# A change to a kernel

A Trainium2 kernel in raw Bass. Each change is traced through the code before it is run; then its result is given, and at the end why.

## The inputs

From the reference program:

~~~python
kernel_name = 'mk_cond_resid_d4_seqx_r4_557a2e'
~~~

The reference program's inputs, by name, type and shape:

~~~text
x: float32 [8, 256, 256]
itok_B_0_2: int32 [8]
fside_Bx8_0: float32 [8, 8]
condB_sharedgateprob: float32 [8]
itok_B_0_8: int32 [8]
itok_B_0_7: int32 [8]
L0_cond_expert_wi: float32 [4, 256, 1024]
L0_cond_expert_wo: float32 [4, 1024, 256]
L0_cond_share_wi: float32 [3, 256, 1024]
L0_cond_share_wo: float32 [3, 1024, 256]
L0_cond_gate_vecs: float32 [3, 4]
L0_cond_gate_w1: float32 [1024, 256]
L0_cond_gate_w2: float32 [256, 4]
L1_cond_Wg: float32 [8, 256, 1024]
L1_cond_Wu: float32 [8, 256, 1024]
L1_cond_Wd: float32 [8, 1024, 256]
L1_cond_Sg: float32 [256, 1024]
L1_cond_Su: float32 [256, 1024]
L1_cond_Sd: float32 [1024, 256]
L2_cond_W1: float32 [10, 256, 64]
L2_cond_b1: float32 [10, 64]
L2_cond_W2: float32 [10, 64, 256]
L2_cond_b2: float32 [10, 256]
L2_cond_gamma: float32 [10, 256]
L2_cond_beta: float32 [10, 256]
L3_cond_weight: float32 [8, 256, 256]
L3_cond_bias: float32 [8, 256]
~~~

## The kernel

This version passes the check below. Parts that the changes do not touch are left out, as marked.

~~~python
import math
import concourse.bass as bass
from concourse import mybir
from contextlib import ExitStack
B, S, D, F = 8, 256, 256, 1024
P = 128
DT = D // P
FT = F // P
MEAN_ROWS = 8
NB = 4
BLK = B * S // NB
NSH = 3
NE1 = 9
A2 = 64
# ... lines 15 to 25 left out
LAST_JOBS = [(0, BLK), (BLK, BLK), (2 * BLK, BLK), (3 * BLK, S), (3 * BLK + S, S)]
# ... lines 27 to 57 left out
AT = {k: c for c, k in enumerate(STREAM)}
def build(nc, xT_d, sh_d, ex_d, l1_d, types_d, types_row_d, gvec_d, gw1_d, gw2_d, prob_d, sgate_d, w1_d, w2_d, b1_d, cols_d, w3_d, bias_d, ident_d, out_d):
# ... lines 60 to 63 left out
    def place(name, shape, dt, over=None, skip=0):
        n = size[dt]
        for s in shape[1:]:
            n *= s
        if over is None:
            at = top[0]
            top[0] += (n + 31) // 32 * 32
        else:
            at = where[over] + skip
        where[name] = at
        return nc.alloc_sbuf_tensor_at(name, shape, dt, offset=at)
    where = {}
    W = place("weights", [P, 6, 2, FT * D], f32r)
    raw = place("raw", [P, RAW, CH], f32)
# ... lines 78 to 83 left out
    gw1 = place("gate_w1", [P, 8, D], f32)
    hid = place("hidden", [P, 2, 2, BLK], f32r)
    gw2 = place("gate_w2", [P, 2, 4], f32)
    ones = place("ones", [P, P], f32)
# ... lines 88 to 115 left out
    gu = [place(f"gate_up{s}", [P, 2, 2, 7 * P], f32r, over="weights", skip=16 * K1 + SLOT * s) for s in range(PAIRS)]
    dn = [place(f"down{s}", [P, 2, 2, D], f32r, over="weights", skip=16 * K1 + SLOT * s + 14 * K1) for s in range(PAIRS)]
    xs = [place(f"x_sum_tiles{j}", [P, 4, BLK], f32, over=f"x_sums{j}", skip=8 * K1) for j in range(2)]
    ws = [place(f"weight_sums{s}", [P, 2, 7 * P], f32, over=f"gate_up{s}", skip=7 * K1) for s in range(PAIRS)]
    cg = place("gate_tile", [P, 3, BLK], f32, over="weights", skip=88 * K1)
    agu = [place(f"shared_up{r}", [P, 2, 2, 7 * P], f32r, over="weights", skip=(16 + 14 * r) * K1) for r in range(2)]
    aws = [place(f"shared_sums_up{r}", [P, 2, 7 * P], f32, over=f"shared_up{r}", skip=7 * K1) for r in range(2)]
    adn = [place(f"shared_down{r}", [P, 2, 2, D], f32r, over="weights", skip=(44 + 4 * r) * K1) for r in range(4)]
    axt = [place("shared_x_sums0", [P, 2, 4, BLK], f32r, over="expert_in"),
           place("shared_x_sums1", [P, 2, 4, BLK], f32r, over="weights")]
    axs = [place(f"shared_x_sum_tiles{r}", [P, 4, BLK], f32, over="weights", skip=8 * r * K1) for r in range(2)]
    alo = place("shared_lo", [P, 4, BLK], f32r, over="gate_w1")
    acc1 = place("shared_block1", [P, NSH, DT, BLK], f32, over="weights", skip=60 * K1)
    acc0 = place("shared_block0", [P, DT, BLK], f32, over="weights", skip=72 * K1)
    acc2 = place("shared_block2", [P, NSH, DT, BLK], f32, over="weights", skip=76 * K1)
# ... lines 131 to 135 left out
    gul = [place(f"last_gate_up{s}", [P, 2, 2, 4 * P], f32r, over="weights", skip=(16 + 8 * s) * K1) for s in range(PAIRS)]
    dnl = [place(f"last_down{s}", [P, 2, 2, D], f32r, over="weights", skip=(48 + 4 * s) * K1) for s in range(PAIRS)]
    ostage = place("out_stage", [P, 2, 4, D], f32, over="weights", skip=8 * K1)
    w3 = [place(f"l3_w{b}", [P, 2, DT * D], f32r, over="weights", skip=(4 * b if b < 2 else 64 + 4 * (b - 2)) * K1)
          for b in range(B)]
    w2 = [place(f"l2_w2_{b}", [2 * A2, 2, D], f32r, over=where_in, skip=2 * K1 * at)
          for b, (where_in, at) in enumerate([("hidden", 2), ("hidden", 3), ("expert_in", 2), ("expert_in", 3),
                                              ("weights", 46), ("weights", 47), ("expert_out", 2), ("expert_out", 3)])]
    biasb = place("l3_bias", [P, B, D], f32, over="shared_sums")
    diag = place("rstd_diag", [P, 4, P], f32, over="shared_sums", skip=4 * B * D)
    ident = place("ident", [P, P], f32, over="shared_sums", skip=4 * B * D + 16 * P)
    small = 4 * B * D + 20 * P
    cols = place("l2_cols", [P, B, 6], f32, over="shared_sums", skip=small)
    b1 = place("l2_b1", [A2, B], f32, over="shared_sums", skip=small + 192)
    var = place("variance", [P, 4], f32, over="shared_sums", skip=small + 224)
    rstd = place("rstd", [P, 4], f32, over="shared_sums", skip=small + 256)
    b2c = place("b2_centered", [P, B, DT], f32, over="shared_sums", skip=small + 288)
    b2s = place("b2_sum", [P, B], f32, over="shared_sums", skip=small + 352)
    w2s = place("w2_sum", [2 * A2, 1], f32, over="shared_sums", skip=small + 384)
    pick = place("pick_rows", [P, 1], f32, over="shared_sums", skip=small + 416)
    w1m = place("l2_w1_mean", [P, B, 2, DT, A2 + MEAN_ROWS], f32r, over="shared_sums", skip=11264)
# ... lines 157 to 164 stand in the diff
            return ctx.enter_context(nc.psum_tensor(name, [P, n, 512], f32))
        def sem(name):
            return ctx.enter_context(nc.semaphore(name))
        up_ps = bank("up", 4)
        sums = [bank("sum0", 2), bank("sum1", 2)]
        unit_ps = [sums[0], sums[0], sums[0], up_ps[:, 2:4], sums[0]]
        raw_full = [sem(f"raw_full{i}") for i in range(RAW)]
        warm = sem("warm")
        first_x, first_w = sem("first_x"), [sem("first_w0"), sem("first_w1")]
        first_hi, first_lo = sem("first_hi"), sem("first_lo")
        x_in = [sem(f"x_in{b}") for b in range(NB)]
        xin_hi, xin_lo = sem("x_in_hi"), sem("x_in_lo")
        sh_a, sh_b = [sem("shared_a0"), sem("shared_a1")], [sem("shared_b0"), sem("shared_b1")]
        sh_q, sh_c = [sem("shared_copied0"), sem("shared_copied1")], [sem("shared_tiles0"), sem("shared_tiles1")]
        sh_hi, sh_lo, sh_down = ([sem(f"{n}{d}") for d in range(4)] for n in ("shared_hi", "shared_lo", "shared_down_done"))
        sh_taken, sh_sum = sem("shared_taken"), sem("shared_w_sums")
        pl_up, pl_hi, pl_lo, pl_down = sem("plain_up"), sem("plain_hi"), sem("plain_lo"), sem("plain_down")
        sxt_sum, sxt_hi, sxt_lo = sem("shared_x_sum"), sem("shared_x_sum_hi"), sem("shared_x_sum_lo")
# ... lines 183 to 189 left out
        w_hi, w_lo = sem("w_hi"), sem("w_lo")
# ... lines 191 to 193 left out
        hid_hi, hid_lo = sem("hid_hi"), sem("hid_lo")
        sum_taken = sem("sum_taken")
        silu_done, gated_done = sem("silu_done"), sem("gated_done")
        gate_up, gate_prod, gate_logits = sem("gate_up"), sem("gate_prod"), sem("gate_logits")
        gate_shift, gate_exp = sem("gate_shift"), sem("gate_exp")
        x_mixed, x_hi, x_lo = sem("x_mixed"), sem("x_hi_done"), sem("x_lo_done")
        chain = sem("dve_chain")
        small_full, cols_full = sem("small_full"), sem("cols_full")
        x2_done, x2_hi, x2_lo = sem("x2_done"), sem("x2_hi"), sem("x2_lo")
        ident_full, w3_added = sem("ident_full"), sem("w3_added")
        w2_centered, b2_sum, b2_done = sem("w2_centered"), sem("b2_sum"), sem("b2_done")
        l2_up, l2_hid, l2_down = sem("l2_up"), sem("l2_hid"), sem("l2_down")
        var_done = sem("var_done")
        centered, sq_low, sq_high = sem("centered"), sem("sq_low"), sem("sq_high")
        var_eps, rstd_done, diag_done, rstd_bc = sem("var_eps"), sem("rstd_done"), sem("diag_done"), sem("rstd_bc")
        y_scaled, normed, x3_done = sem("y_scaled"), sem("normed"), sem("x3_done")
        x3_hi, x3_lo, l3_done = sem("x3_hi"), sem("x3_lo"), sem("l3_done")
# ... lines 211 to 217 stand in the diff
        q_done = [sem("gate_copied"), sem("up_copied")]
        c_done = [sem("gate_tiles"), sem("up_tiles")]
        sil_done, gat_done, hi_done, lo_done = sem("silu_tiles"), sem("gated_tiles"), sem("tile_hi"), sem("tile_lo")
        w_sum, xt_sum, xt_hi, xt_lo = sem("w_sums"), sem("x_sums"), sem("x_sums_hi"), sem("x_sums_lo")
        out_ready, stored = sem("out_ready"), [sem("stored0"), sem("stored1")]
        def ss_of(e, j, s):
            return (2 * e + j) * PAIRS + s
        def x_block_of(j, i):
            return slice((2 * j + i) * BLK, (2 * j + i + 1) * BLK)
        def gate_ps(tb):
            return sums[0]
        def ex_slot(n):
            return slice(n // 2 % 2 * S, (n // 2 % 2 + 1) * S)
        def last_steps(step, hooks):
            for T in range(40):
                job = T // FT
                step(T, *LAST_JOBS[job])
                for h in hooks.get(T, []):
                    h()
        def placed(stages):
            hooks = {}
            for name in STAGES:
                for u in range(len(WHEN)):
                    if name in stages and name in WHEN[u]:
                        hooks.setdefault(WHEN[u][name], []).append((u, STAGES.index(name), stages[name]))
            return {T: [lambda f=f, u=u: f(u) for u, _, f in sorted(v, key=lambda c: c[:2])] for T, v in hooks.items()}
# ... lines 244 to 248 left out
        END = len(LAST_JOBS) - 1
# ... lines 250 to 252 left out
        part_ps, scaled_ps = up_ps[:, 0:2, 0:D], sums[1][:, :, 0:D]
# ... lines 254 to 279 left out
        def _(sp):
# ... lines 281 to 331 left out
            for b in range(B):
# ... lines 333 to 338 left out
                sp.dma_start(b1[:, b:b + 1], b1_d[langs[b]]).then_inc(small_full, 16)
                sp.dma_start(biasb[:, b], bias_d[subjs[b]].to_broadcast([P, D])).then_inc(small_full, 16)
# ... lines 341 to 350 left out
        def _(pe):
# ... lines 352 to 466 left out
            def l0_up(tb, n):
# ... lines 468 to 478 left out
                wt = lambda hl, dt: exin[:, q % 2, hl, f % 2 * D + dt * P:f % 2 * D + (dt + 1) * P]
# ... lines 480 to 484 left out
            def l0_down(tb, n):
# ... lines 486 to 499 left out
                wt = lambda hl, dt: exout[:, q % 2, hl, f % 2 * D + dt * P:f % 2 * D + (dt + 1) * P]
# ... lines 501 to 522 left out
            def gate_second(tb):
                pe.wait_ge(gate_prod, tb)
                pe.matmul(gate_ps(tb)[:, 1, 0:8], ones[:], gprod[:].rearrange("p b c -> p (b c)"),
# ... lines 526 to 665 left out
            def b2_stage():
                pe.wait_ge(cols_full, 16 * B)
                pe.wait_ge(sum_taken, NB * NJ + 4 * NS)
                pe.matmul(unit_ps[0][:, 1, 0:DT * B], ones[:], cols[:, :, 0:DT], start=True, stop=True).then_inc(b2_sum, 1)
            def l2_up_stage(i):
# ... lines 671 to 674 left out
                    pe.wait_ge(b2_done, 1)
                if i in (1, 2):
                    pe.wait_ge(out_ready, 2 * i - 1)
                if i == END:
                    pe.wait_ge(out_ready, 5)
                for b in range(b0, b0 + nb):
                    t, c = slice(b * S, (b + 1) * S), slice(b % 2 * S, (b % 2 + 1) * S)
                    for dt in range(DT):
                        if b == b0:
                            pe.wait_ge(x2_lo, DT * i + dt + 1)
                        last = product(unit_ps[i][0:A2 + MEAN_ROWS, 0, c], w1m[:, b, 0, dt], w1m[:, b, 1, dt],
                                       xh[:, dt, t], xl[:, dt, t], dt == 0, dt == DT - 1)
                last.then_inc(l2_up, 1)
            def l2_down_stage(i):
                b0, nb, t0, c0, n = unit(i)
                if i in (1, 2):
                    pe.wait_ge(out_ready, 2 * i)
# ... lines 692 to 697 stand in the diff
                    c = slice(b % 2 * S, (b % 2 + 1) * S)
                    for m in range(DT):
                        out, k = unit_ps[i][:, m, c], slice(m * P, (m + 1) * P)
# ... lines 701 to 708 stand in the diff
                pe.wait_ge(sq_high, i + 1)
                for q in range(c0 // P, (c0 + n) // P):
                    for dt in range(1 if i < SUMMED else DT):
                        last = pe.matmul(unit_ps[i][:, 1, q:q + 1], sq[:, dt, q * P:(q + 1) * P], ones[:, 0:1],
                                         start=dt == 0, stop=i < SUMMED or dt == DT - 1)
                last.then_inc(var_done, 1)
            def rstd_stage(i):
                b0, nb, t0, c0, n = unit(i)
                pe.wait_ge(diag_done, i + 1)
                pe.matmul(unit_ps[i][:, 1, c0:c0 + n], ones[:],
                          diag[:, c0 // P:(c0 + n) // P].rearrange("p q n -> p (q n)"),
                          start=True, stop=True).then_inc(rstd_bc, 1)
            def l3_stage(i, part):
                b0, nb, t0, c0, n = unit(i)
                half = n // P // 2
                for q in range(c0 // P + part * half, c0 // P + (part + 1) * half):
                    b = b0 + (q - c0 // P) // 2
                    t = slice(t0 - c0 + q * P, t0 - c0 + (q + 1) * P)
                    out = unit_ps[i][:, part, q % half * D:(q % half + 1) * D]
                    for dt in range(DT):
                        c = slice(dt * D, (dt + 1) * D)
# ... lines 730 to 736 left out
            for _ in range(8):
                pe.matmul(up_ps[:, 3, 0:P], ones[:], ones[:], start=True, stop=True)
            def beta_part(i):
# ... lines 740 to 744 left out
                for q in range(2):
                    out = part_ps[:, q]
                    for dt in range(DT):
                        c = slice(dt * D, (dt + 1) * D)
# ... lines 749 to 752 left out
            def x_part(i, q):
                b0, nb, t0, c0, n = unit(i)
                out, t = part_ps[:, q], slice(t0 + q * P, t0 + (q + 1) * P)
                for dt in range(DT):
                    c = slice(dt * D, (dt + 1) * D)
                    pe.matmul(out, xh[:, dt, t], w3[b0][:, 0, c], start=False, stop=False, skip_group_check=True)
                    pe.matmul(out, xh[:, dt, t], w3[b0][:, 1, c], start=False, stop=False, skip_group_check=True)
                    last = pe.matmul(out, xl[:, dt, t], w3[b0][:, 0, c], start=False, stop=dt == DT - 1,
                                     skip_group_check=True)
                last.then_inc(part_done, 1)
            def scaled_part(i):
                b0, nb, t0, c0, n = unit(i)
                pe.wait_ge(x2_done, 5 * DT)
                for q in range(2):
                    out, t = scaled_ps[:, q], slice(q * P, (q + 1) * P)
                    for dt in range(DT):
                        c = slice(dt * D, (dt + 1) * D)
# ... lines 770 to 794 left out
            hooks = placed({"up": l2_up_stage, "down": l2_down_stage, "var": var_stage,
                            "rstd": rstd_stage, "l3a": lambda i: l3_stage(i, 0), "l3b": lambda i: l3_stage(i, 1),
                            "beta": beta_part, "scaled": scaled_part})
            hooks.setdefault(9, []).insert(0, b2_stage)
# ... lines 799 to 809 left out
            last_steps(last_step, hooks)
            for T in range(40, 60):
                if T < 42:
                    last_down(T - 2, S)
                for h in hooks.get(T, []):
                    h()
        @block.scalar
        def _(act):
            A = nc.scalar.activation
            def expert_hi(ring, part, s, q):
                key = ("expert", q)
                act.wait_ge(raw_full[raw_slot(key)], raw_fill(key))
                A(ring[:, q % 2, 0], raw[:, raw_slot(key), part * 512:(part + 1) * 512], ACT.Copy).then_inc(s, 1)
            def mixed_hi(tb):
                act.wait_ge(x_mixed, tb)
                sl = slice((tb - 1) * BLK, tb * BLK)
                A(xh[:, :, sl], x[:, :, sl], ACT.Copy).then_inc(x_hi, 1)
            def mixed_hi_part(tb, dt):
                act.wait_ge(x_mixed, tb)
                sl = slice((tb - 1) * BLK, tb * BLK)
                last = A(xh[:, dt, sl], x[:, dt, sl], ACT.Copy)
# ... lines 831 to 835 left out
            def sh_copied(a, i, out, ps):
                if a > 2:
                    act.wait_ge(sh_lo[i], a - 2)
                A(out, ps, ACT.Copy).then_inc(sh_q[a % 2], 1)
            def sh_tile_hi(a, d, src):
# ... lines 841 to 844 left out
                A(hi[:, d], src, ACT.Relu).then_inc(sh_hi[d], 1)
            def shared_up_hi(p):
# ... lines 847 to 854 left out
                A(agu[r][:, 0, :, 0:3 * P], src[:, :, 0:3 * P], ACT.Copy)
                act.wait_ge(sh_sum, 4 * p)
                A(agu[r][:, 0, :, 3 * P:7 * P], aws[r][:, :, 3 * P:7 * P], ACT.Copy).then_inc(w_hi, 1)
            def shared_down_hi(p):
# ... lines 859 to 864 left out
                for i in range(2):
                    last = A(adn[(2 * p + i) % 4][:, 0].rearrange("p f n -> p (f n)"),
                             raw[:, raw_slot(key), i * 512:(i + 1) * 512], ACT.Copy)
                last.then_inc(w_hi, 1)
            def first_part(dst, src):
                A(dst, src, ACT.Copy).then_inc(first_hi, 1)
            def shared_x_hi(gr, i):
# ... lines 872 to 874 left out
                A(axt[gr][:, 0, i], axs[gr][:, i], ACT.Copy).then_inc(sxt_hi, 1)
            def x_in_hi(b):
                act.wait_ge(x_in[b], 16)
                A(xh[:, :, b * BLK:(b + 1) * BLK], x[:, :, b * BLK:(b + 1) * BLK], ACT.Copy).then_inc(xin_hi, 1)
# ... lines 879 to 881 left out
            A(mhalf[:], mhalf[:], ACT.Copy).then_inc(warm, 1)
# ... lines 883 to 895 left out
            def plain_hi(n):
# ... lines 897 to 899 left out
                A(hi[:, n % 4], up_ps[:, n % 4], ACT.Relu).then_inc(pl_hi, 1)
# ... lines 901 to 963 left out
            def early_up_hi(s, n):
# ... lines 965 to 967 left out
                if n < 2:
                    A(gu[s][:, 0, m, 0:3 * P], l1_pairs(o, m, 0, 3), ACT.Copy)
                else:
                    last = A(gu[s][:, 0, m, 3 * P:7 * P], ws[s][:, m, 3 * P:7 * P], ACT.Copy)
                    if n == 3:
                        last.then_inc(w_hi, 1)
            def early_down_hi(n):
                o = PLAIN0 + D_AT[0]
                l1_wait(act, o)
                last = A(dn[n][:, 0].rearrange("p f n -> p (f n)"), l1_src(o)[:, n * 512:(n + 1) * 512], ACT.Copy)
# ... lines 978 to 981 left out
            def l0_block(tb, hooks):
                for n in range(L0_STEPS):
# ... lines 984 to 989 left out
                    A(hid[:, n % 2, 0, ex_slot(n)], up_ps[:, n % 4, 0:S], ACT.Relu).then_inc(hid_hi, 1)
# ... lines 991 to 1002 left out
                    for h in hooks.get(n, []):
                        h()
            def xt_hi_part(j, i):
                act.wait_ge(xt_sum, 4 * j + i + 1)
                A(xt[j][:, 0, i], xs[j][:, i], ACT.Copy).then_inc(xt_hi, 1)
            def raw_pairs(o, lo_b, hi_b):
                return raw[:, raw_slot(("plain", o))].rearrange("p (m n) -> p m n", m=2)[:, :, lo_b * P:hi_b * P]
            def gate_up_hi(e, s):
# ... lines 1011 to 1013 left out
                A(gu[s][:, 0, :, 0:3 * P], raw_pairs(o, 0, 3), ACT.Copy)
                A(gu[s][:, 0, :, 3 * P:7 * P], ws[s][:, :, 3 * P:7 * P], ACT.Copy).then_inc(w_hi, 1)
            def down_hi(e, s):
# ... lines 1017 to 1020 left out
                for i in range(2):
                    last = A(dn[s + i][:, 0].rearrange("p f n -> p (f n)"),
                             raw[:, raw_slot(("plain", o)), i * 512:(i + 1) * 512], ACT.Copy)
                last.then_inc(w_hi, 1)
            def last_gate_up_hi(s):
# ... lines 1026 to 1030 left out
                A(gul[s][:, 0], raw_pairs(o, 0, 4), ACT.Copy).then_inc(w_hi, 1)
            def last_down_hi(s):
# ... lines 1033 to 1036 left out
                for i in range(2):
                    last = A(dnl[s + i][:, 0].rearrange("p f n -> p (f n)"),
                             raw[:, raw_slot(("plain", o)), i * 512:(i + 1) * 512], ACT.Copy)
                last.then_inc(w_hi, 1)
            hooks = {9 + 2 * n: [lambda n=n: early_up_hi(0, n)] for n in range(4)}
            hooks.update({17 + 2 * n: [lambda n=n: early_up_hi(1, n)] for n in range(4)})
            hooks.update({25 + 2 * n: [lambda n=n: early_down_hi(n)] for n in range(2)})
            l0_block(0, hooks)
            for tb in range(1, NB - 1):
                l0_block(tb, {})
            hooks = {n: [lambda i=i: xt_hi_part(0, i)] for i, n in enumerate((11, 15, 19, 23))}
            hooks[25] = [silu_table]
            l0_block(NB - 1, hooks)
            def copied(m, out, ps):
                A(out, ps, ACT.Copy).then_inc(q_done[m], 1)
            def silu(k, i, src):
                A(cg[:, RING[i]], src, ACT.Silu).then_inc(sil_done, 1)
            def tile_hi(k, i):
# ... lines 1055 to 1057 left out
                A(hi[:, i], cu[:, i], ACT.Copy).then_inc(hi_done, 1)
# ... lines 1059 to 1119 left out
            def last_tile(n, N):
# ... lines 1121 to 1132 left out
                A(hi[:, f % 2, 0:N], cu[:, f % 2, 0:N], ACT.Copy).then_inc(hid_hi, 1)
            def late_hi(b):
# ... lines 1135 to 1138 left out
                A(w3[b][:, 0], raw[:, s, 0:512], ACT.Copy)
                A(w1m[:, b, 0, :, 0:A2], raw[:, s, 512:640].rearrange("p (t m) -> p t m", t=DT), ACT.Copy)
                act.wait_ge(w2_centered, b + 1)
                A(w2[b][A2:2 * A2, 1], pick[A2:2 * A2].to_broadcast([A2, D]), ACT.Copy)
                A(w2[b][:, 0], raw[:, s, 640:896], ACT.Copy).then_inc(w_hi, 1)
            def unit_hi(ready, done, i, dt):
                b0, nb, t0, c0, n = unit(i)
                act.wait_ge(ready, DT * i + dt + 1)
                A(xh[:, dt, t0:t0 + n], x[:, dt, t0:t0 + n], ACT.Copy).then_inc(done, 1)
            def first_square(i):
                if i >= SUMMED:
                    return
                b0, nb, t0, c0, n = unit(i)
                c = slice(c0, c0 + n)
                act.wait_ge(centered, DT * i + 1)
                A(sq[:, 0, c], y[:, 0, c], ACT.Square).then_inc(sq_first, 1)
            def scale_stage(i):
                b0, nb, t0, c0, n = unit(i)
                act.wait_ge(sq_low, i + 1)
                act.wait_ge(sq_high, i + 1)
                for b in range(b0, b0 + nb):
                    c = slice(b % 2 * S, (b % 2 + 1) * S)
                    for dt in range(DT):
                        last = A(y[:, dt, c], y[:, dt, c], ACT.Copy, scale=cols[:, b, 2 + dt:3 + dt])
                last.then_inc(y_scaled, 1)
            def hid_hi_stage(i):
# ... lines 1165 to 1181 stand in the diff
                for q in range(c0 // P, (c0 + n) // P):
                    last = A(diag[:, q], ident[:], ACT.Copy, scale=rstd[:, q:q + 1])
                last.then_inc(diag_done, 1)
            def beta_hi_part():
                act.wait_ge(l3_done, 2)
                for dt in range(DT):
                    A(xh[:, dt, beta_at], cols[:, END_B, 4 + dt:5 + dt].to_broadcast([P, P]), ACT.Copy).then_inc(beta_hi, 1)
            def split_hi_part(i):
                b0, nb, t0, c0, n = unit(i)
                for dt in range(DT):
                    act.wait_ge(centered, DT * i + dt + 1)
                    A(xh[:, dt, split_at], y[:, dt, c0:c0 + n], ACT.Copy,
                      scale=cols[:, b0, 2 + dt:3 + dt]).then_inc(split_hi, 1)
            def both_hi(ready, done, i):
                for dt in range(DT):
                    unit_hi(ready, done, i, dt)
            hooks = placed({"x2": lambda i: both_hi(x2_done, x2_hi, i), "x3": lambda i: both_hi(x3_done, x3_hi, i),
# ... lines 1199 to 1202 left out
            for b in reversed(range(B)):
                hooks.setdefault(late_step(b), []).insert(0, lambda b=b: late_hi(b))
            hooks.setdefault(24, []).append(beta_hi_part)
            hooks[0] = [lambda: last_gate_up_hi(2)]
            hooks[1] = [lambda: last_gate_up_hi(3)]
            hooks[2] = [lambda: last_down_hi(2)]
            last_steps(lambda T, tok, N: last_tile(T, N), hooks)
            for T in range(40, 60):
                for h in hooks.get(T, []):
                    h()
        @block.gpsimd
        def _(pool):
            def lo_part(dst, src, hi):
                return nc.gpsimd.tensor_tensor(dst, src, hi.bitcast(f32), ALU.subtract)
# ... lines 1217 to 1243 left out
            def shared_sums(p):
# ... lines 1245 to 1255 left out
                G(s2, s1, l11, ALU.subtract).then_inc(sh_sum, 1)
                G(s3, l11, l21, ALU.subtract).then_inc(sh_sum, 1)
                pool.wait_ge(sh_sum, 4 * p - 2)
                G(s4, l12, s2, ALU.subtract).then_inc(sh_sum, 1)
# ... lines 1260 to 1275 left out
            def shared_x_sum(gr, i):
# ... lines 1277 to 1285 left out
                (lambda: G(x1, x[:, 0, b], x[:, 0, a], ALU.subtract), lambda: G(x2, x[:, 1, b], x1, ALU.subtract),
                 lambda: G(x3, x[:, 1, b], x[:, 0, b], ALU.subtract),
                 lambda: G(x4, x[:, 1, a], x2, ALU.subtract))[i]().then_inc(sxt_sum, 1)
# ... lines 1289 to 1291 left out
            def x_sum_half(j, i, h):
# ... lines 1293 to 1296 left out
                last = (lambda: G(x1, x[:, 0, b], x[:, 0, a], ALU.subtract), lambda: G(x2, x[:, 1, b], x1, ALU.subtract),
                        lambda: G(x3, x[:, 1, b], x[:, 0, b], ALU.subtract),
                        lambda: G(x4, x[:, 1, a], x2, ALU.subtract))[i]()
# ... lines 1300 to 1307 left out
            def x_sums(j):
                a, b = x_block_of(j, 0), x_block_of(j, 1)
                x1, x2, x3, x4 = (xs[j][:, i] for i in range(4))
                G(x1, x[:, 0, b], x[:, 0, a], ALU.subtract).then_inc(xt_sum, 1)
                pool.wait_ge(xt_sum, 4 * j + 1)
                G(x2, x[:, 1, b], x1, ALU.subtract).then_inc(xt_sum, 1)
                G(x3, x[:, 1, b], x[:, 0, b], ALU.subtract).then_inc(xt_sum, 1)
                pool.wait_ge(xt_sum, 4 * j + 2)
                G(x4, x[:, 1, a], x2, ALU.subtract).then_inc(xt_sum, 1)
# ... lines 1317 to 1320 left out
            def weight_sums(e, s):
# ... lines 1322 to 1333 left out
                G(s2, s1, l11, ALU.subtract).then_inc(w_sum, 1)
                G(s3, l11, l21, ALU.subtract).then_inc(w_sum, 1)
                pool.wait_ge(w_sum, base + 2)
                G(s4, l12, s2, ALU.subtract).then_inc(w_sum, 1)
# ... lines 1338 to 1359 left out
            def early_sum(s, n):
# ... lines 1361 to 1367 left out
                if n == 0:
                    G(s1, l21, l22, ALU.add).then_inc(w_sum, 1)
                    G(s3, l11, l21, ALU.subtract).then_inc(w_sum, 1)
                else:
                    pool.wait_ge(w_sum, 4 * s + 1)
                    G(s2, s1, l11, ALU.subtract).then_inc(w_sum, 1)
                    pool.wait_ge(w_sum, 4 * s + 3)
                    G(s4, l12, s2, ALU.subtract).then_inc(w_sum, 1)
# ... lines 1376 to 1441 left out
            for e in range(NS):
                weight_sums(e, 2)
                if e == 0:
                    weight_sums(e, 3)
                    pool.wait_ge(gate_shift, NB)
                    G(gexp[:].rearrange("p b c -> p (b c)"), ebase[:].to_broadcast([P, 8]),
# ... lines 1448 to 1480 left out
            def w3_plus_one(b):
                s = raw_slot(("plain", PLAIN0 + L1_CH * NE1 + b))
                pool.wait_ge(raw_full[s], late_fill(b))
                for dt in range(DT):
                    w = raw[:, s, dt * (D + P):dt * (D + P) + P]
                    last = G(w, w, ident[:], ALU.add)
                last.then_inc(w3_added, 1)
            def late_lo(b):
# ... lines 1489 to 1492 left out
                lo_part(w1m[:, b, 1, :, 0:A2], raw[:, s, 512:640].rearrange("p (t m) -> p t m", t=DT), w1m[:, b, 0, :, 0:A2])
                lo_part(w2[b][0:A2, 1], raw[0:A2, s, 640:896], w2[b][0:A2, 0]).then_inc(w_lo, 1)
            def square_lo_stage(i):
# ... lines 1496 to 1500 left out
                G(sq[:, 0, c], y[:, 0, c], y[:, 0, c], ALU.mult).then_inc(sq_low, 1)
# ... lines 1502 to 1513 left out
            hooks = placed({"square": square_lo_stage, "eps": rstd_stage})
            for T in range(60):
                for h in hooks.get(T, []):
                    h()
        @block.vector
        def _(dve):
            V = nc.vector
            n_chain = [0]
            def linked(ins):
                ins.then_inc(chain, 1)
                n_chain[0] = n_chain[0] + 1
                dve.wait_ge(chain, n_chain[0])
            def constants():
                dve.wait_ge(const_full, 16 * SMALL)
                V.tensor_copy(typesf[:], types[:])
                linked(V.tensor_reduce(gmax[:], gvec[:], AX.X, ALU.max))
                V.tensor_tensor(gp[:], gvec[:], gmax[:].rearrange("p (t o) -> p t o", o=1).to_broadcast([P, 3, 4]),
                                ALU.subtract).then_inc(softp, 1)
                linked(V.tensor_scalar(omg[:], sg[:], -1.0, 1.0, ALU.mult, ALU.add))
                V.tensor_tensor(coef[:, 0:NE1 - 1, :], prob[:].rearrange("p b e -> p e b"),
                                omg[:].rearrange("p (o b) -> p o b", o=1).to_broadcast([P, NE1 - 1, B]), ALU.mult)
                V.tensor_copy(coef[:, NE1 - 1, :], sg[:]).then_inc(consts, 1)
            def expert_weights():
                dve.wait_ge(softe, 1)
                linked(V.tensor_reduce(gmax[:], gp[:], AX.X, ALU.add))
                linked(V.reciprocal(gmax[:], gmax[:]))
                linked(V.tensor_tensor(gp[:], gp[:], gmax[:].rearrange("p (t o) -> p t o", o=1).to_broadcast([P, 3, 4]),
                                       ALU.mult))
                for t in range(3):
                    dst = wab if t == 0 else wtmp
                    for s in range(2):
                        last = V.tensor_scalar(dst[:, s], typesf[:], float(t), gp[:, t, t + s:t + s + 1],
                                               ALU.is_equal, ALU.mult)
                    linked(last)
                    if t:
                        linked(V.tensor_tensor(wab[:], wab[:], wtmp[:], ALU.add))
            V.memset(ones[:], 1.0)
            V.memset(ebase[:], math.e)
            V.memset(mhalf[:], -0.5).then_inc(warm, 1)
            def first_lo_part(done, n, dst, src, hi, out):
                dve.wait_ge(done, n)
                V.tensor_tensor(dst, src, hi.bitcast(f32), ALU.subtract).then_inc(out, 1)
            def shared_tile_lo(a, d, src):
                dve.wait_ge(sh_hi[d], a - 1)
                V.scalar_tensor_tensor(alo[:, d], src, 0.0, hi[:, d].bitcast(f32), ALU.max, ALU.subtract).then_inc(sh_lo[d], 1)
# ... lines 1559 to 1566 left out
            def x_in_lo(b):
                dve.wait_ge(xin_hi, 4 - b)
                sl = slice(b * BLK, (b + 1) * BLK)
                V.tensor_tensor(xl[:, :, sl], x[:, :, sl], xh[:, :, sl].bitcast(f32), ALU.subtract).then_inc(xin_lo, 1)
# ... lines 1571 to 1575 left out
            def plain_lo(n):
                dve.wait_ge(pl_hi, n + 1)
                V.scalar_tensor_tensor(alo[:, n % 4], up_ps[:, n % 4], 0.0, hi[:, n % 4].bitcast(f32),
                                       ALU.max, ALU.subtract).then_inc(pl_lo, 1)
# ... lines 1580 to 1631 left out
            def l0_take(tb, jj):
# ... lines 1633 to 1636 left out
                if s == 0:
                    V.tensor_scalar(ex, pair[:, :, 0:S], w, None, ALU.mult).then_inc(sum_taken, 1)
                else:
                    dve.wait_ge(sum_taken, NJ * tb + jj)
                    V.scalar_tensor_tensor(ex, pair[:, :, 0:S], w, ex, ALU.mult, ALU.add).then_inc(sum_taken, 1)
# ... lines 1642 to 1646 left out
            def gate_shared():
                dve.wait_ge(gate_pre_up, 1)
                linked(V.tensor_copy(gpre[:].rearrange("p m b -> p (m b)"), gate_ps(1)[:, 1, 16:32]))
            def gate_hidden(tb):
                dve.wait_ge(gate_up, tb)
                linked(V.tensor_tensor(r1[:], gate_ps(tb)[:, 0, 0:4].rearrange("p (m b) -> p m b", m=2),
                                       gpre[:, :, 2 * tb - 2:2 * tb], ALU.add))
                linked(V.tensor_scalar(r1[:], r1[:], 0.0, None, ALU.max))
                for b in range(2):
                    last = V.tensor_scalar(gprod[:, b], gw2[:, 0], r1[:, 0, b:b + 1], None, ALU.mult)
                linked(last)
                for b in range(2):
                    last = V.scalar_tensor_tensor(gprod[:, b], gw2[:, 1], r1[:, 1, b:b + 1], gprod[:, b], ALU.mult, ALU.add)
                last.then_inc(gate_prod, 1)
            def gate_shifted(tb):
                dve.wait_ge(gate_logits, tb)
                lg = gate_ps(tb)[:, 1, 0:8].rearrange("p (b c) -> p b c", b=2)
                linked(V.tensor_reduce(glmax[:], lg, AX.X, ALU.max))
                V.tensor_tensor(gexp[:], lg, glmax[:].rearrange("p (b o) -> p b o", o=1).to_broadcast([P, 2, 4]),
                                ALU.subtract).then_inc(gate_shift, 1)
            def gate_probs(tb):
                dve.wait_ge(gate_exp, tb)
                linked(V.tensor_reduce(gsum[:], gexp[:], AX.X, ALU.add))
                linked(V.reciprocal(gsum[:], gsum[:]))
                linked(V.tensor_tensor(g[:], gexp[:], gsum[:].rearrange("p (b o) -> p b o", o=1).to_broadcast([P, 2, 4]),
                                       ALU.mult))
            def mix(part, b, tb=NB):
                p = (tb - 1) * BLK + b * S
                xb = x[:, :, p:p + S]
                if part == "experts":
                    ins = V.scalar_tensor_tensor(xb, xb, g[:, b, 0:1], xh[:, :, p:p + S].bitcast(f32), ALU.mult, ALU.add)
                elif part == "lo":
                    ins = V.tensor_tensor(xb, xb, xl[:, :, p:p + S].bitcast(f32), ALU.add)
                else:
                    ins = V.scalar_tensor_tensor(xb, accs[tb - 1][part][:, :, b * S:(b + 1) * S], g[:, b, part + 1:part + 2], xb,
                                                 ALU.mult, ALU.add)
                if part == "experts" and tb == NB:
                    ins.then_inc(x_experts, 1)
                elif part != NSH - 1:
                    linked(ins)
# ... lines 1687 to 1690 left out
            def expert_lo(q):
                s = raw_slot(("expert", q))
                dve.wait_ge(exout_hi, q + 1)
                V.tensor_tensor(exout[:, q % 2, 1], raw[:, s, 512:1024], exout[:, q % 2, 0].bitcast(f32),
                                ALU.subtract).then_inc(exout_lo, 1)
            def l0_block(tb):
                for n in range(L0_STEPS):
# ... lines 1698 to 1705 left out
                    V.scalar_tensor_tensor(hid[:, n % 2, 1, ex_slot(n)], up_ps[:, n % 4, 0:S], 0.0,
                                           hid[:, n % 2, 0, ex_slot(n)].bitcast(f32), ALU.max, ALU.subtract).then_inc(hid_lo, 1)
# ... lines 1708 to 1728 left out
            def pair_take(k, to):
                e, j = k // (2 * PAIRS), k // PAIRS % 2
                dve.wait_ge(d_done, 4 * k + 3 + to)
                for h in range(2):
                    b = 4 * j + 2 * to + h
                    t = slice(b * S, (b + 1) * S)
                    last = V.scalar_tensor_tensor(x[:, :, t], sums[1 - to][:, :, h * S:(h + 1) * S], coef[:, e, b:b + 1],
                                                  x[:, :, t], ALU.mult, ALU.add)
# ... lines 1737 to 1740 left out
            def gated_tile(k, i, up):
                dve.wait_ge(sil_done, 4 * k + i + 1)
                V.tensor_tensor(cu[:, i], up, cg[:, RING[i]], ALU.mult).then_inc(gat_done, 1)
            def tile_lo(k, i):
                dve.wait_ge(hi_done, 4 * k + i + 1)
                V.tensor_tensor(lo[:, i], cu[:, i], hi[:, i].bitcast(f32), ALU.subtract).then_inc(lo_done, 1)
# ... lines 1747 to 1805 left out
            def last_take(job, tok, N):
                e = NE1 - 1
                dve.wait_ge(down_done, L0_ALL + FT * (job + 1))
                for dt in range(DT):
                    for h in range(N // S):
                        xb = x[:, dt, tok + h * S:tok + (h + 1) * S]
                        b = tok // S + h
                        last = V.scalar_tensor_tensor(xb, sums[1][:, dt, h * S:(h + 1) * S],
                                                      coef[:, e, b:b + 1], xb, ALU.mult, ALU.add)
                    last.then_inc(x2_done, 1)
            def last_tile(n, N):
# ... lines 1817 to 1821 left out
                V.tensor_tensor(cu[:, f % 2, 0:N], uu, cg[:, f % 2, 0:N], ALU.mult).then_inc(gated_done, 1)
                for h in within.get(n, []):
                    h()
                if n == 1:
                    pair_take(NSS - 1, 0)
                    pair_take(NSS - 1, 1)
                dve.wait_ge(hid_hi, L0_ALL + n + 1)
                V.tensor_tensor(lo[:, f % 2, 0:N], cu[:, f % 2, 0:N], hi[:, f % 2, 0:N].bitcast(f32),
                                ALU.subtract).then_inc(hid_lo, 1)
                if f == 0 and n:
                    last_take(n // FT - 1, *LAST_JOBS[n // FT - 1])
            def center_w2(b):
                s = raw_slot(("plain", PLAIN0 + L1_CH * NE1 + b))
                dve.wait_ge(raw_full[s], late_fill(b))
                w = raw[:, s, 640:896]
                if b == 0:
                    dve.wait_ge(ident_full, 16)
                    V.tensor_tensor(pick[:], ident[:, A2:A2 + 1], ident[:, A2 + 32:A2 + 33], ALU.add)
                if b:
                    dve.wait_ge(w2_centered, b)
                linked(V.tensor_reduce(w2s[:], w, AX.X, ALU.add))
# ... lines 1843 to 1858 stand in the diff
                    dve.wait_ge(ready, DT * i + dt + 1)
                    V.tensor_tensor(xl[:, dt, t0:t0 + n], x[:, dt, t0:t0 + n], xh[:, dt, t0:t0 + n].bitcast(f32),
                                    ALU.subtract).then_inc(done, 1)
# ... lines 1862 to 1871 stand in the diff
                if i:
                    dve.wait_ge(x3_done, DT * min(i, SUMMED))
                for dt in range(DT):
                    for b in range(b0, b0 + nb):
                        c = slice(b % 2 * S, (b % 2 + 1) * S)
                        last = V.scalar_tensor_tensor(y[:, dt, c], unit_ps[i][:, dt, c], b2c[:, b, dt:dt + 1],
                                                      x[:, dt, b * S:(b + 1) * S], ALU.add, ALU.add)
                    last.then_inc(centered, 1)
            def square_stage(i):
                b0, nb, t0, c0, n = unit(i)
                c = slice(c0, c0 + n)
                dve.wait_ge(centered, DT * (i + 1))
                V.tensor_tensor(sq[:, 1, c], y[:, 1, c], y[:, 1, c], ALU.mult).then_inc(sq_high, 1)
                if i < SUMMED:
                    dve.wait_ge(sq_first, i + 1)
                    dve.wait_ge(sq_high, i + 1)
                    V.tensor_tensor(sq[:, 0, c], sq[:, 0, c], sq[:, 1, c], ALU.add).then_inc(sq_low, 1)
            def eps_stage(i):
# ... lines 1890 to 1892 left out
                V.tensor_scalar(var[:, qs], unit_ps[i][:, 1, qs], 1.0 / D, 1e-5, ALU.mult, ALU.add).then_inc(var_eps, 1)
            def norm_stage(i):
# ... lines 1895 to 1898 left out
                for dt in range(DT):
                    V.tensor_tensor(y[:, dt, c], unit_ps[i][:, 1, c], y[:, dt, c], ALU.mult).then_inc(normed, 1)
# ... lines 1901 to 1909 left out
            def beta_lo_part():
                dve.wait_ge(l3_done, 2)
                for dt in range(DT):
                    dve.wait_ge(beta_hi, dt + 1)
                    V.tensor_tensor(xl[:, dt, beta_at], cols[:, END_B, 4 + dt:5 + dt].to_broadcast([P, P]),
                                    xh[:, dt, beta_at].bitcast(f32), ALU.subtract).then_inc(beta_lo, 1)
            def split_lo_part(i):
                b0, nb, t0, c0, n = unit(i)
                for dt in range(DT):
                    dve.wait_ge(split_hi, dt + 1)
                    V.scalar_tensor_tensor(xl[:, dt, split_at], y[:, dt, c0:c0 + n], cols[:, b0, 2 + dt:3 + dt],
                                           xh[:, dt, split_at].bitcast(f32), ALU.mult, ALU.subtract).then_inc(split_lo, 1)
            def base_stage(i):
# ... lines 1923 to 1925 left out
                for part in range(2):
                    dve.wait_ge(part_done, part + 1)
                    V.tensor_tensor(ostage[:, i % 2, c0 // P + part], part_ps[:, part], biasb[:, b0], ALU.add).then_inc(base_done, 1)
            def final_stage(i):
                b0, nb, t0, c0, n = unit(i)
                dve.wait_ge(rstd_done, i + 1)
                for part in range(2):
                    q = c0 // P + part
                    dve.wait_ge(base_done, part + 1)
                    dve.wait_ge(scaled_done, part + 1)
                    V.scalar_tensor_tensor(ostage[:, i % 2, q], scaled_ps[:, part], rstd[:, q:q + 1],
                                           ostage[:, i % 2, q], ALU.mult, ALU.add).then_inc(out_ready, 1)
            def out_stage(i, part):
                b0, nb, t0, c0, n = unit(i)
                half = n // P // 2
                q = c0 // P + part * half
                b = b0 + (q - c0 // P) // 2
                dve.wait_ge(l3_done, 2 * i + part + 1)
                if i >= 2 and not part:
                    dve.wait_ge(stored[i % 2], 32 * (i // 2))
                V.tensor_tensor(ostage[:, i % 2, q:q + half],
                                unit_ps[i][:, part, 0:half * D].rearrange("p (q n) -> p q n", q=half),
                                biasb[:, b:b + 1].to_broadcast([P, half, D]), ALU.add).then_inc(out_ready, 1)
            hooks = placed({"x2": lambda i: both_lo(x2_hi, x2_lo, i), "x3l": lambda i: both_lo(x3_hi, x3_lo, i),
                            "hid": hid_stage, "res": res_stage, "square": square_stage, "eps": eps_stage,
                            "norm": norm_stage, "add": add_stage,
                            "outa": lambda i: out_stage(i, 0), "outb": lambda i: out_stage(i, 1),
                            "split": split_lo_part, "base": base_stage, "final": final_stage})
            within = placed({"within": hid_stage})
            for b in range(B):
                hooks.setdefault(late_step(b) - 1, []).append(lambda b=b: center_w2(b))
# ... lines 1957 to 1962 stand in the diff
                    last_take(4, *LAST_JOBS[4])
                for h in hooks.get(T, []):
                    h()
def kernel(**inputs):
    import numpy as np
    import concourse.bacc as bacc
    from concourse import mybir
    from concourse.bass_utils import run_bass_kernel_spmd
    v = {k: np.asarray(a) for k, a in inputs.items()}
    def by_rows(w):
        n = w.shape[0]
        return w.reshape(n, DT, P, FT, P).transpose(0, 2, 3, 1, 4).reshape(n, P, FT * D)
    def by_hidden(w):
        n = w.shape[0]
        return w.reshape(n, FT, P, D).transpose(0, 2, 1, 3).reshape(n, P, FT * D)
    ei = by_rows(v["L0_cond_expert_wi"]).reshape(4, P, 4, 512)
    eo = by_hidden(v["L0_cond_expert_wo"]).reshape(4, P, 4, 512)
# ... lines 1980 to 1985 left out
    sh_dn = v["L0_cond_share_wo"].reshape(NSH, 2, 4, P, D).transpose(0, 1, 3, 2, 4).reshape(NSH, 2, P, CH)
# ... lines 1987 to 1989 left out
    downs = cat("L1_cond_Wd", "L1_cond_Sd").reshape(NE1, 2, 4, P, D).transpose(0, 1, 3, 2, 4).reshape(NE1, 2, P, CH)
    l1 = np.stack([both[:, 0], both[:, 1], downs[:, 0], both[:, 2], both[:, 3], downs[:, 1]], axis=1).reshape(-1, P, CH)
    col = lambda a: a.reshape(-1, DT, P).transpose(0, 2, 1)
    arrays = {
# ... lines 1994 to 1998 left out
        "gw1": v["L0_cond_gate_w1"].reshape(8, P, D).transpose(1, 0, 2),
# ... lines 2000 to 2002 left out
        "w1": v["L2_cond_W1"].reshape(-1, DT, P, A2).transpose(0, 2, 1, 3).reshape(-1, P, DT * A2),
        "w2": np.concatenate([v["L2_cond_W2"], v["L2_cond_W2"]], axis=1),
        "b1": v["L2_cond_b1"][:, :, None],
        "cols": np.concatenate([col(v["L2_cond_b2"]), col(v["L2_cond_gamma"]), col(v["L2_cond_beta"])], axis=2),
        "w3": v["L3_cond_weight"].transpose(0, 2, 1).reshape(-1, DT, P, D).transpose(0, 2, 1, 3).reshape(-1, P, DT * D),
        "bias": v["L3_cond_bias"][:, None, :],
# ... lines 2009 to 2014 left out
    out = nc.dram_tensor("out", (B * S, D), mybir.dt.float32, kind="ExternalOutput").ap()
    build(nc, ap["xT"], ap["shared"], ap["experts"], ap["l1"], ap["types"], ap["types_row"], ap["gvec"], ap["gw1"],
          ap["gw2"], ap["prob"], ap["sgate"], ap["w1"], ap["w2"], ap["b1"], ap["cols"], ap["w3"],
          ap["bias"], ap["ident"], out)
    r = run_bass_kernel_spmd(nc, [arrays], core_ids=[0])
    return r.results[0]["out"].reshape(B, S, D)
~~~

## The check

Each version is built for the chip and then run in the instruction-level simulator with its race detector on. The run must end, and the outputs must be finite and agree with the reference within bounds. A version can fail by a data race, a semaphore race, a deadlock, NaN or inf, wrong values, a read of memory that it has not written, or a refusal by the build. The simulator fills memory that was never written with NaN and refuses most reads of bytes that still belong to an earlier tile. The race detector takes semaphore waits and drains, with what follows from them, as order. Queue order serves between TensorE's matmuls and transposes, except in the row-tile case below; on another engine it does not order a compute instruction's write after an earlier compute instruction's read, whatever the distance. It also counts as data races, when nothing orders them, two engines on one PSUM bank and 32-partition quadrant, reads included; two matmuls from different row tiles of one tiling mode into one bank and quadrant; and two Pool instructions in which different Q7 cores both read or both write the same 16 partitions, the cores being counted from each operand's start partition. A wait on an engine's compute instruction covers its earlier compute instructions. Most reads of SBUF or PSUM bytes last written under another tensor's name are refused, padding included.

## Change 1, to the kernel above

~~~diff
--- before.py
+++ after.py
@@ -157,8 +157,8 @@
     y = place("y", [P, DT, BLK], f32, over="raw")
     sq = place("squares", [P, DT, BLK], f32, over="raw", skip=4096)
     ru = place("l2_hidden", [A2, BLK], f32, over="raw", skip=8192)
-    u = place("l2_hidden_r", [2 * A2, BLK], f32r, over="raw", skip=10240)
-    v = place("l2_mean_hidden", [2 * A2, BLK], f32r, over="raw", skip=12288)
+    uv = place("l2_hidden_r", [2 * A2, 2, BLK], f32r, over="raw", skip=10240)
+    u, v = uv[:, 0], uv[:, 1]
     ctx = ExitStack()
     with ctx:
         def bank(name, n):
@@ -211,7 +211,7 @@
         beta_hi, beta_lo, split_hi, split_lo = sem("beta_hi"), sem("beta_lo"), sem("split_hi"), sem("split_lo")
         hid_relu, sq_first = sem("hid_relu"), sem("sq_first")
         x_experts, x_low_added = sem("x_experts"), sem("x_low_added")
-        base_done, mean_rows = sem("base_done"), sem("mean_rows_zero")
+        base_done = sem("base_done")
         part_done, scaled_done = sem("part_done"), sem("scaled_done")
         a_done, b_done = [sem("gate_a"), sem("up_a")], [sem("gate_b"), sem("up_b")]
         d_done = sem("down_pair")
@@ -692,6 +692,7 @@
                 if i == END:
                     pe.wait_ge(out_ready, 6)
                     x_part(i, 0)
+                    x_part(i, 1)
                 pe.wait_ge(hid_relu, i + 1)
                 pe.wait_ge(l2_hid, i + 1)
                 for b in range(b0, b0 + nb):
@@ -701,8 +702,6 @@
                         pe.matmul(out, w2[b][:, 0, k], u[:, c], start=True, stop=False)
                         last = pe.matmul(out, w2[b][:, 1, k], v[:, c], start=False, stop=True)
                 last.then_inc(l2_down, 1)
-                if i == END:
-                    x_part(i, 1)
             def var_stage(i):
                 b0, nb, t0, c0, n = unit(i)
                 pe.wait_ge(sq_low, i + 1)
@@ -1165,17 +1164,16 @@
                 b0, nb, t0, c0, n = unit(i)
                 if i == 0:
                     act.wait_ge(w_lo, PLAIN0 + L1_CH * NE1 + B)
-                    act.wait_ge(mean_rows, 1)
                 act.wait_ge(l2_up, i + 1)
                 if i:
                     act.wait_ge(l2_down, i)
                     act.wait_ge(l2_hid, i)
                 for b in range(b0, b0 + nb):
                     c = slice(b % 2 * S, (b % 2 + 1) * S)
-                    for out in (ru, u, v):
-                        A(out[0:A2, c], unit_ps[i][0:A2, 0, c], ACT.Relu, bias=b1[:, b:b + 1])
-                c, m = slice(c0, c0 + n), slice(A2, A2 + MEAN_ROWS)
-                A(v[m, c], unit_ps[i][m, 0, c], ACT.Copy).then_inc(hid_relu, 1)
+                    A(ru[:, c], unit_ps[i][0:A2, 0, c], ACT.Relu, bias=b1[:, b:b + 1])
+                    twice = unit_ps[i][0:A2, 0, c].rearrange("p (o n) -> p o n", o=1).to_broadcast([A2, 2, S])
+                    last = A(uv[0:A2, :, c], twice, ACT.Relu, bias=b1[:, b:b + 1])
+                last.then_inc(hid_relu, 1)
             def diag_stage(i):
                 b0, nb, t0, c0, n = unit(i)
                 act.wait_ge(rstd_done, i + 1)
@@ -1843,16 +1841,16 @@
                 V.scalar_tensor_tensor(w, w2s[:].to_broadcast([2 * A2, D]), -1.0 / D, w, ALU.mult,
                                        ALU.add).then_inc(w2_centered, 1)
             def center_b2():
-                same = ones[:].rearrange("p (b t m) -> p b t m", b=B, t=DT)
-                for h, value in enumerate((-1.0 / D, 0.0)):
-                    V.tensor_scalar(w1m[:, :, h, :, A2:A2 + MEAN_ROWS], same, value, None, ALU.mult)
                 dve.wait_ge(b2_sum, 1)
                 linked(V.tensor_reduce(b2s[:], unit_ps[0][:, 1, 0:DT * B].rearrange("p (b t) -> p b t", t=DT), AX.X, ALU.add))
                 V.scalar_tensor_tensor(b2c[:], b2s[:].rearrange("p (b t) -> p b t", t=1).to_broadcast([P, B, DT]),
                                        -1.0 / D, cols[:, :, 0:DT], ALU.mult, ALU.add).then_inc(b2_done, 1)
+            def mean_columns(h):
+                same = ones[:].rearrange("p (b t m) -> p b t m", b=B, t=DT)
+                V.tensor_scalar(w1m[:, :, h, :, A2:A2 + MEAN_ROWS], same, (-1.0 / D, 0.0)[h], None, ALU.mult)
             def zero_rows():
                 dve.wait_ge(w_lo, PLAIN0 + L1_CH * NE1 + B)
-                V.tensor_scalar(v[A2:2 * A2], ones[A2:2 * A2, 0:1].to_broadcast([A2, BLK]), 0.0, None, ALU.mult).then_inc(mean_rows, 1)
+                V.tensor_scalar(v[A2:2 * A2], ones[A2:2 * A2, 0:1].to_broadcast([A2, BLK]), 0.0, None, ALU.mult)
             def both_lo(ready, done, i):
                 b0, nb, t0, c0, n = unit(i)
                 for dt in range(DT):
@@ -1862,10 +1860,14 @@
             def hid_stage(i):
                 b0, nb, t0, c0, n = unit(i)
                 c = slice(c0, c0 + n)
+                dve.wait_ge(l2_up, i + 1)
+                if i:
+                    dve.wait_ge(l2_down, i)
+                m, r = slice(A2, A2 + MEAN_ROWS), slice(A2 + 32, A2 + 32 + MEAN_ROWS)
+                linked(V.tensor_copy(v[m, c], unit_ps[i][m, 0, c]))
+                V.tensor_tensor(v[r, c], unit_ps[i][m, 0, c], v[m, c].bitcast(f32), ALU.subtract)
                 dve.wait_ge(hid_relu, i + 1)
-                V.tensor_tensor(u[A2:2 * A2, c], ru[:, c], u[0:A2, c].bitcast(f32), ALU.subtract)
-                m, r = slice(A2, A2 + MEAN_ROWS), slice(A2 + 32, A2 + 32 + MEAN_ROWS)
-                V.tensor_tensor(v[r, c], unit_ps[i][m, 0, c], v[m, c].bitcast(f32), ALU.subtract).then_inc(l2_hid, 1)
+                V.tensor_tensor(u[A2:2 * A2, c], ru[:, c], u[0:A2, c].bitcast(f32), ALU.subtract).then_inc(l2_hid, 1)
             def res_stage(i):
                 b0, nb, t0, c0, n = unit(i)
                 dve.wait_ge(l2_down, i + 1)
@@ -1957,6 +1959,8 @@
             hooks.setdefault(24, []).append(beta_lo_part)
             hooks.setdefault(9, []).append(center_b2)
             hooks.setdefault(10, []).append(zero_rows)
+            for h in range(2):
+                hooks.setdefault(4 + h, []).append(lambda h=h: mean_columns(h))
             last_steps(lambda T, tok, N: last_tile(T, N), hooks)
             for T in range(40, 60):
                 if T == 42:
~~~

### Trace

1. Hunks in diff order.
- Placement: `u` (raw+10240) and `v` (raw+12288) become two views of one tensor `uv` [128, 2, 512] f32r at raw+10240.
- Semaphore `mean_rows` is removed.
- `l2_down_stage`: at `END`, `x_part(i, 1)` moves from after the unit's matmuls to before them (`part_ps[:, 1]`, `part_done`).
- ACT hidden stage: no `mean_rows` wait; one Relu writes both halves of `uv[0:A2]`; the mean-row Copy goes; `hid_relu` sits on the last Relu.
- DVE: the mean columns of `w1m` leave `center_b2` (T=9) for `mean_columns(h)` at T=4 and 5; `zero_rows` loses its increment.
- DVE `hid_stage`: waits on `l2_up` and `l2_down`, copies the mean rows itself, and increments `l2_hid` on the last instruction.

2. Placement. `uv` takes 2*512*4 = 4096 bytes, 10240 to 14336. Before, `u` held 10240 to 12288 and `v` 12288 to 14336, so the bytes are identical. `u` and `v` are now access patterns, and slicing one is already done with `up_ps[:, 2:4]` in `unit_ps[3]`. Is a byte read under a name that did not write it? Every writer of `u`, `v` and `uv` now uses the one name. Rows 0:64 come from ACT; `u` rows 64:128 come from the DVE subtraction; `v` rows 64:128 come from `zero_rows`, then rows 64:72 and 96:104 are rewritten. All 128 contraction rows are therefore written.

3. `x_part(END, 1)`. It writes bank 1 of `up_ps`. The wait `out_ready >= 6` stands above it, and `l2_up_stage(END)` has already waited on `x2_lo` for both dt, so `xh` and `xl` are complete. `x_part(i, 0)` still comes first, so `part_done` 1 and 2 keep their meaning for `base_stage`. Could DVE be reading `part_ps[:, 0]` meanwhile? That is bank 0 and the matmuls write bank 1. Unit END's own output lies in `sums[0]`, a different bank, so its `start=True` does not disturb the open group. The split writes into `xh` follow `centered`, hence `l2_down`, hence these matmuls.

4. ACT operand. `twice` is a PSUM slice [64, 256] viewed as [64, 1, 256] and broadcast to [64, 2, 256]; `omg` is broadcast over its middle dimension in the same way. The output `uv[0:A2, :, c]` is [64, 2, 256] with step 512. ACT may read PSUM, and a zero step is only another element step. Bias is `b1[:, b:b+1]`, [64, 1]. The values match the earlier ones: both copies are relu(hidden + b1) rounded to f32r, and `ru` keeps full precision.

5. ACT counts. Unit 0 has two samples and four Relus; the last increments `hid_relu` to 1 and covers the other three. For i = 1 the waits `l2_down >= 1` and `l2_hid >= 1` protect `uv` from PE's earlier reads and `ru` from DVE's. At END, with one sample, the last Relu makes the count 5. The initial `w_lo` wait, which protects the raw slots, remains. The removed `mean_rows` wait ordered ACT's old write of `v[m]` after the zeroing; ACT now writes rows 0:64 only, disjoint from `v[A2:2*A2]`.

6. PSUM sharing. DVE reads `unit_ps[i][m, 0, c]`, partitions 64 to 71, quadrant 2. ACT may be reading partitions 0 to 63 of the same bank, quadrants 0 and 1. The Trainium skill's PSUM page states that different quadrants of one bank may be accessed together. Against PE, the up matmul writes 72 rows, so quadrants 0 to 2; `dve.wait_ge(l2_up, i + 1)` orders the read after it. The next PE write to that bank, in `l2_down_stage`, waits on `hid_relu` and `l2_hid`, which cover both readers.

7. DVE data flow. `linked(V.tensor_copy(v[m, c], ...))` waits on `chain` before the subtraction reads `v[m, c]`, so the same-engine read after write is fenced. The subtraction takes one PSUM and one SBUF input, both starting at partition 64, and writes at 96. Then `u[A2:]` takes `ru` and `u[0:A2]`, both from partition 0, after `hid_relu`. `l2_hid` on this last instruction covers the two before it.

8. Next trip, i = 1. The copy overwrites `v[m, c]`, which DVE's own subtraction of unit 0 read and PE read too. DVE waits `l2_down >= 1`; PE incremented that after `l2_hid >= 1`, which follows the subtraction. Both write-after-read pairs close. Is there a cycle? DVE formerly waited `hid_relu`, itself behind `l2_up` and `l2_down`; the new first waits are a subset, so none is added.

9. First trip, i = 0. `zero_rows` writes `v[64:128]` and now increments nothing; the copy rewrites rows 64:72 on the same engine. In the old order ACT needed `mean_rows` before `hid_relu`, so DVE's unit 0 `hid_stage` must already have stood after `zero_rows` (T=10), or it would have hung. Is the overlapping write ordered by more than the queue? In `last_tile(11)` DVE increments `gated_done` and then waits on `hid_hi` from ACT's copy of `cu`, presumably made after `gated_done`; a later hook is then behind the zeroing. ACT's wait there and the `WHEN` table are not printed, and `within` hooks run before the `hid_hi` wait, so a placement at n = 11 would leave only queue order. The Trainium skill describes Vector instructions as draining before the next starts, but warns that this is no fence for a read after a write. This is write after write, with no read between, and the check's stated exclusion is write after read. Rows 96:104 are safe, because the `chain` wait covers `zero_rows`. The pair remains a modest risk, not a shown fault.

10. `mean_columns`. `same` is `ones` as [128, 8, 2, 8], 128 columns; the target `w1m[:, :, h, :, 64:72]` is [128, 8, 2, 8]. ACT and Pool write columns 0:64 only, so the bytes do not meet. PE's first reader is `l2_up_stage`, whose `b2_done` wait (T=9 on DVE) covers T=4 and 5. Is the `shared_sums` region free that early? By T=1, `pair_take(NSS - 1, ...)` has waited for the last pair's `d_done`, so PE's pair-phase reads are finished. The original use of `shared_sums` is in left-out lines; nothing printed reads it at T=4 to 8 other than the late tensors.

11. Numbers. Mean columns are -1/256 and 0, both exact; hi and lo mean rows sum as before, with DVE now making the rounded part. Its output dtype is f32r, as for the existing lo writes. `hid_relu` and `l2_hid` each rise by one per unit.

12. Weighing. The riskiest new access is the DVE copy into `v[m, c]`: `dve.wait_ge(l2_up, i + 1)` and `dve.wait_ge(l2_down, i)` order it after PE's earlier matmuls on its operands, and the `linked` wait orders the DVE subtraction after it. What remains is the unfenced overwrite after `zero_rows` and the earlier `w1m` write, neither shown to fail. The forecast is a pass, with a data race as the next likeliest end.

Verdict before the run: it passes the check (chance of passing: 79 in 100).

### Result

The version failed with a data race.

~~~text
RaceCondition: Single-core race (core 0)
WRITE(l2_hidden_r_161) without proper synchronization with prior op WRITE(l2_hidden_r_161) which is DVE instruction #1522, but this WRITE is only synchronized with DVE instructions through #1520.
Prior Instruction I-20285 : DVE TensorScalarPtr wait:S[w_lo]>=84 out=[dt.float32r@l2_hidden_r_161_set+66048:[[1024, 64], [1, 512]]] in=[dt.float32@ones_60_set+8192:[[128, 64], [0, 512]], 0] op0=AluOpType.mult reverse0=False op1=AluOpType.bypass reverse1=False apply_transpose=False is_tensor_scalar_addr=False is_scalar_tensor_tensor=False is_tensor_tensor_scan=False negate_second_output=False 
Current Instruction I-20289 : DVE TensorCopy wait:S[l2_up]>=1 out=[dt.float32r@l2_hidden_r_161_set+66048:[[1024, 8], [1, 512]]] in=[dt.float32@sum0_set+65536:[[1024, 8], [1, 512]]]  update:S[dve_chain]++1
~~~

## Trying a fix

Step 9 found this pair. I-20285, DVE #1522, is the `zero_rows` write of 64 partitions of `v`; I-20289 is the `hid_stage` copy onto 8 of them, ordered only through #1520. Linking the zeroing supplies the completion wait before any later write.

~~~diff
--- before.py
+++ after.py
@@ -1851,5 +1851,5 @@
             def zero_rows():
                 dve.wait_ge(w_lo, PLAIN0 + L1_CH * NE1 + B)
-                V.tensor_scalar(v[A2:2 * A2], ones[A2:2 * A2, 0:1].to_broadcast([A2, BLK]), 0.0, None, ALU.mult)
+                linked(V.tensor_scalar(v[A2:2 * A2], ones[A2:2 * A2, 0:1].to_broadcast([A2, BLK]), 0.0, None, ALU.mult))
             def both_lo(ready, done, i):
                 b0, nb, t0, c0, n = unit(i)
~~~

`linked` raises `chain` on the zeroing and makes DVE wait for it, so the copies into rows 64:72 and the subtractions into 96:104 follow it. The counter and its waits are kept by `n_chain` in issue order, and the wait needs no other engine, so no cycle or count error is added. The remaining risk is a later fault hidden by the early stop, in the moved `x_part`, the broadcast Relu or the END unit. Chance of passing: 89 in 100.

The patched version passed the check.

The run confirms that, with `linked` on the zeroing, the check finds no race, hang or wrong value; the patched version was not run on a chip. The patch cures the fault by adding a completion wait between the two writes. It gives up only the freedom of DVE to go on before the zeroing completes, and keeps every part of the change. The run showed no later fault of the kind the forecast allowed for.

## Why change 1 failed

The deciding rule comes from the check and the message: semaphore waits and drains order two DVE writes of the same bytes, and queue position does not.

Before the change, `zero_rows` incremented `mean_rows`, ACT waited on it before writing `v[m, c]`, and DVE wrote `v[r, c]` only after `hid_relu`.

Whether a chip is harmed stays open: both runs were in the simulator. The Trainium skill's PSUM page calls the Vector queue strict FIFO, which gives the order of issue and is not by itself a wait for completion.

The trace in hindsight. Step 9 reached the exact pair, then set it aside as "a modest risk, not a shown fault". It reasoned that because "the check's stated exclusion is write after read", two DVE writes could lean on queue order. The check takes semaphore waits and drains as order and lets queue order serve between TensorE's matmuls and transposes, except in the row-tile case, which leaves nothing for an unfenced DVE pair.

Step 9 also looked for accidental order through `hid_hi`, while noting that `within` hooks run before that wait. The printed `last_tile` shows that a `within` hook at n = 11 gets no protection from it. The race report fits such a placement, but the `WHEN` table is not printed, so the placement is inferred.

Step 5 closed the removed wait by saying that ACT no longer writes those rows of `v`, without asking what now orders the new DVE writer after `zero_rows`. Comparing the old chain `mean_rows`, `hid_relu` with the new first wait, `l2_up`, would have shown the loss. Step 12 repeated the mistake by ranking the pair below a pass. Step 7, on the `linked` copy, and step 8, on the next trip, hold.

To carry over. When a removed semaphore ordered a write before a later overwrite, and both writes now stand on one engine other than TensorE, look for a semaphore wait or a drain that orders them, directly or through another engine; under this check, queue position on such an engine is not order.
